# A change to a kernel

A Trainium2 kernel in raw Bass. Each change is traced through the code before it is run; then its result is given, and at the end why.

## The inputs

The reference program's inputs, by name, type and shape:

~~~text
x: float32 [1250, 1024]
src: int32 [20000]
dst: int32 [20000]
L0_gnn_W: float32 [1024, 1024]
L0_gnn_a: float32 [1, 2048]
L0_mix_w_query_left: float32 [1024, 1024]
L0_mix_w_query_right: float32 [1024, 1024]
L0_mix_w_key: float32 [1024, 1024]
L0_mix_w_value: float32 [1024, 1024]
L0_ffn_gate_W: float32 [1024, 8]
L0_ffn_gate_b: float32 [8]
L0_ffn_expert_W: float32 [8, 1024, 1024]
L0_ffn_expert_b: float32 [8, 1024]
~~~

## The kernel

This version passes the check below. Parts that the changes do not touch are left out, as marked.

~~~python
from contextlib import ExitStack
import concourse.bass as bass
from concourse import mybir
def gps_layer(nc, x, src, dst, gnn_W, gnn_a, w_ql, w_qr, w_key, w_value, gate_W, gate_b, expert_W, expert_b, out):
    f32, f32r = mybir.dt.float32, mybir.dt.float32r
    f16, bf16 = mybir.dt.float16, mybir.dt.bfloat16
    i32, i16, u8 = mybir.dt.int32, mybir.dt.int16, mybir.dt.uint8
    ALU, ACT, AX = mybir.AluOpType, mybir.ActivationFunctionType, mybir.AxisListType
    P = 128
    N, D = x.shape
    E = src.shape[0]
    NE = expert_b.shape[0]
    NT = (N + P - 1) // P
    KB = D // P
    HALF = 512
    NH = D // HALF
    MB = HALF // P
    ROWS = [min(P, N - t * P) for t in range(NT)]
    EP = 125
    EC = E // EP
    EH = EC // 2
    assert EP * EC == E
    NB = 7
    MERGE_Q = 9
    NTAB = 2
    CHC = 20
    NCH = EC // CHC
    TILE_CELLS = P * NT * P
    CELLS = NT * TILE_CELLS
    LATER = 1024.0
    assert EC % CHC == 0 and CHC % NTAB == 0 and EP < LATER and CELLS + P < 2 ** 24
# ... lines 32 to 38 stand in the diff
        lo = 0 if not QC else QC[-1][0] + QC[-1][1]
        QC.append((lo, ((N - lo) // (3 - c) + 1) // 2 * 2))
    QW = max(w for _, w in QC)
    assert sum(w for _, w in QC) == N and N % 2 == 0
    base = (nc.sbuf_base + 31) // 32 * 32
    RING, BIG, ACC, RAW, QT, SMALL = 0, 16384, 36864, 47104, 49152, 52224
    ctx = ExitStack()
    with ctx:
        def at(name, word, shape, dt=f32):
            return nc.alloc_sbuf_tensor_at(name, shape, dt, offset=base + 4 * word)
        small_at = [SMALL]
        def small(name, shape, dt=f32):
            words = 1
            for s in shape[1:]:
                words *= s
            if dt == f16:
                words = (words + 1) // 2
            t = at(name, small_at[0], shape, dt)
            small_at[0] += (words + 7) // 8 * 8
            assert base + 4 * small_at[0] <= nc.sbuf_usable_end
            return t
        def sem(name):
            return ctx.enter_context(nc.semaphore(name))
        w_hi = [at(f"w_hi{s}", RING + 8192 * s, [P, KB, HALF], f32r) for s in range(2)]
        w_lo = [at(f"w_lo{s}", RING + 8192 * s + 4096, [P, KB, HALF], f32r) for s in range(2)]
        kv_in = [at(f"kv_in{s}", RING + 8192 * s + 4096, [P, KB, HALF]) for s in range(2)]
        w_raw = at("w_raw", RAW, [P, 2, 2, HALF])
# ... lines 66 to 80 left out
        t_hi = at("t_hi", T0, [P, KB, HALF], f32r)
        t_lo = at("t_lo", T0 + 4096, [P, KB, HALF], f32r)
        kv_out = at("kv_out", T0 + 8192, [P, 4, HALF])
        xt_hi = at("xt_hi", BIG, [P, KB, N], f32r)
        xt_lo = at("xt_lo", BIG + KB * N, [P, KB, N], f32r)
        A = ACC
# ... lines 87 to 89 left out
        X = A + 6144
        qs = at("qs", X, [P, 3, QW])
        xm = at("xm", X + HALF, [P, 2, HALF])
# ... lines 93 to 95 left out
        assert X + 3 * HALF <= CNT and CNT + 2 * NT * P + 2 * P <= QT
        hs = at("hs", X, [P, 4, HALF])
        a_bc = at("a_bc", QT, [P, 2 * D])
        a_junk = at("a_junk", QT + 2 * D, [P, HALF])
# ... lines 100 to 102 left out
        K0 = RING + 12288
        zeros = at("zeros", K0, [P, NT * P])
        src_i = at("src_i", K0 + 1280, [P, 2, EP], i32)
        dst_i = at("dst_i", K0 + 1536, [P, 2, EP], i32)
        src_t = at("src_t", K0 + 1792, [P, 2, EP], i32)
        dst_t = at("dst_t", K0 + 2048, [P, 2, EP], i32)
        key_r = at("key_r", K0 + 2304, [P, 2, P])
        key_t = at("key_t", K0 + 2560, [P, 2, EP])
        ROW_AT = [QT, BIG + 17408]
        rows = [at(f"rows{i}", ROW_AT[i], [P, CHC * EP]) for i in range(2)]
        same = [at(f"same{i}", QT + 2504 + 64 * i, [P, EP], bf16) for i in range(4)]
        key_c = at("key_c", QT + 2760, [P, EC])
        assert NT * P <= 1280 and 2 * P <= 256 and CHC * EP <= 2504 and EP <= 128 and 2760 + EC <= 3072
# ... lines 116 to 119 left out
        assert EP <= 880 and CHC <= 32 and ACC + 2 * NUP <= RAW - 1024
        ATT_N = NT * P
        att_at = [(X + 1536, A + 4096, A + 4096 + ATT_N), (RING, RING + ATT_N, RING + 2 * ATT_N)]
# ... lines 123 to 125 left out
        assert A + 4096 + 2 * ATT_N <= X + HALF and X + 1536 + ATT_N <= CNT
        R2 = RING + 3 * ATT_N
# ... lines 128 to 131 left out
        xg = at("xg", R2 + 9 * D, [P, 2, KB, P])
        R3 = R2 + 11 * D
        gw = at("gw", R3, [P, KB, NE])
        att_sum = at("att_sum", R3 + KB * NE, [P, 2, P])
        att_part = at("att_part", R3 + KB * NE + 2 * P, [P, NT // 2, P])
        assert NT == 10 and R3 + KB * NE + 2 * P + NT // 2 * P <= BIG
        e_hi = [at("e_hi0", BIG, [P, KB, D], f32r), at("e_hi1", RING, [P, KB, D], f32r)]
        NLO = 3
# ... lines 140 to 146 stand in the diff
        lt_hi = at("lt_hi", EX + D, [P, KB, P], f32r)
        lt_lo = at("lt_lo", EX + 2 * D, [P, KB, P], f32r)
        y = at("y", EX + 3 * D, [P, D])
        NBIAS = 4
        assert EX + 6 * D <= RAW
        pad_r = at("pad_r", SMALL - HALF, [P, NE, P], f16)
        pad_c = at("pad_c", EX + 3 * D + HALF, [P, NE, NSLOT], f16)
        G = RAW
        def gate(name, shape, dt=f32):
            nonlocal G
            words = 1
            for d in shape[1:]:
                words *= d
            if dt in (f16, bf16):
                words = (words + 1) // 2
            t = at(name, G, shape, dt)
            G += (words + 7) // 8 * 8
            assert G <= SMALL - HALF
            return t
# ... lines 166 to 184 left out
        p_lo = gate("p_lo", [P, 2, NT], f16)
# ... lines 186 to 190 left out
        io16 = gate("io16", [P, P], f16)
        p_h16 = gate("p_h16", [P, 2, NT], f16)
        tokv16 = gate("tokv16", [P, NT], f16)
        io_mid = at("io_mid", EX, [P, P, NT], f16)
        io_slot = at("io_slot", EX + P * NT // 2, [P, NSLOT, 2 * NT], f16)
        assert P * NT // 2 + NSLOT * NT <= D
        YB = G
        tok_r = gate("tok_r", [P, 2, P, NT], f16)
        tok_c = gate("tok_c", [P, NSLOT, 2 * NT], f16)
        tok_s = gate("tok_s", [P, NSLOT, 2 * NT], bf16)
        tok_w = gate("tok_w", [P, 2 * NT, 3, NSLOT], bf16)
        w_part = gate("w_part", [P, 3, 2 * NT], bf16)
        w_rest = gate("w_rest", [P, 2 * NT])
        yb = at("yb", YB, [P, D])
# ... lines 205 to 211 stand in the diff
        ones = small("ones", [P, P])
        stats = small("stats", [P, 2, 6])
        mvx = small("mvx", [P, 2, 2])
        sdx = small("sdx", [P, 2])
        mv = small("mv", [P, 2])
        mean = small("mean", [P, NT])
        rstd = small("rstd", [P, NT])
        nt1 = small("nt1", [P, 1])
        nt2 = small("nt2", [P, 1])
        al = small("al", [P, NT])
        ar = small("ar", [P, NT])
        rsum = small("rsum", [P, NT])
        SH = small_at[0]
        small_at[0] += 2 * EC
        addr_i = at("addr_i", SH, [P, EC], i32)
# ... lines 227 to 234 left out
        pad_t = at("pad_t", SH + 88, [P, NE])
        out_seen = at("out_seen", SH + 104, [P, NE])
        al2 = small("al2", [P, NH, NT])
        ar2 = small("ar2", [P, NH, NT])
        gb = small("gb", [P, NE])
        w12 = small("w12", [P, 2 * NT])
        bounds = small("bounds", [P, NE + 1], i32)
# ... lines 242 to 249 stand in the diff
        ps = ctx.enter_context(nc.psum_tensor("ps", [P, 8, HALF], f32))
        kv_d = nc.dram_tensor("kv_d", (D, D), f32).ap()
        mix_d = nc.dram_tensor("mix_d", (N, D), f32).ap()
        xn2_d = nc.dram_tensor("xn2_d", (N, D), f32).ap()
        h_d = nc.dram_tensor("h_d", (N, D), f32).ap()
        q_d = nc.dram_tensor("q_d", (D, N), f32).ap()
        al_d = nc.dram_tensor("al_d", (NT * P, 1), f32).ap()
        cnt_d = [nc.dram_tensor(f"cnt_d{i}", (CELLS + P, 1), f32).ap() for i in range(NTAB)]
        key_d = nc.dram_tensor("key_d", (E, 1), f32).ap()
        def half(w, h):
            return w.rearrange("(k p) n -> p k n", p=P)[:, :, h * HALF:(h + 1) * HALF]
# ... lines 261 to 272 left out
        for m in range(KB):
            lo, width = m * P, D - m * P
            cut = [width] if width <= HALF else [HALF, width - HALF]
# ... lines 276 to 282 left out
        XN_PARTS = [[(0, HALF), (HALF, D)]] + [[(0, D)]] * (NT - 1)
# ... lines 284 to 297 left out
        assert sorted(XT_FIRST) == sorted((t, g) for t in XT_ORDER[:XT_AHEAD] for g in range(2))
# ... lines 299 to 313 left out
        phase("Q", [("act", "dve")[i % 2] for i, _ in Q_SEQ])
# ... lines 315 to 337 left out
        def q_job(i, c):
            return first["Q"] + Q_SEQ.index((i, c))
# ... lines 340 to 376 left out
        s_gate_used, s_gate, s_gexp = sem("s_gate_used"), sem("s_gate"), sem("s_gexp")
        s_tri2, s_gtot, s_gtotp, s_toks, s_tokp, s_route = (sem(n) for n in (
            "s_tri2", "s_gtot", "s_gtotp", "s_toks", "s_tokp", "s_route"))
        s_er = [[sem(f"s_er{b}_{k}") for k in range(0, KB, 2)] for b in range(NLO)]
        s_wtab, s_wsum, s_wslot = sem("s_wtab"), sem("s_wsum"), sem("s_wslot")
        s_bias = [sem(f"s_bias{b}") for b in range(NBIAS)]
        s_ehi, s_elo = sem("s_ehi"), sem("s_elo")
# ... lines 384 to 389 stand in the diff
        s_chain = sem("s_chain")
        s_pool = sem("s_pool")
        block = ctx.enter_context(nc.Block())
        ring_free = {2: first["T0"] + KB, 3: first["KV0"] + 4, 4: first["KV0"] + KB, 5: first["T1"] + KB,
                     6: first["KV1"] + 4, 7: first["KV1"] + KB}
        GNN_END = gnn_job[NT - 1] + 3
        FIRST_LO = 4
# ... lines 397 to 408 left out
        assert NCH * CH_JOBS == 3 * KB
        @block.sync
        def _(sp):
# ... lines 412 to 424 left out
            def load_rows(c):
                if c >= 2:
                    sp.wait_ge(s_pos, c - 1)
                sp.dma_start(rows[c % 2][:, :], key_d[c * CHC * EP:(c + 1) * CHC * EP, :].rearrange("n o -> o n").partition_broadcast(P)
                             ).then_inc(s_row[c % 2], 16)
            u = 0
            for _ in range(2):
# ... lines 432 to 442 left out
            for _ in range(2):
# ... lines 444 to 448 left out
            for _ in range(2):
# ... lines 450 to 456 left out
            for h in range(NH):
                for m in range(KB):
# ... lines 459 to 463 left out
                    for _ in range(LOADS[m]):
# ... lines 465 to 469 left out
                    sp.dma_start(kv_d[m * P:(m + 1) * P, h * HALF:(h + 1) * HALF], kv_out[:, m % 4]).then_inc(s_kvs[m % 4], 16)
                if h == 0:
                    for _ in range(UNITS):
# ... lines 473 to 484 left out
            for h in range(NH):
                for t in range(NT):
                    n, w = NT * h + t, ROWS[t]
                    sp.wait_ge(*released(h_job(h, t)))
                    sp.dma_start(h_d[t * P:t * P + w, h * HALF:(h + 1) * HALF], hs[0:w, n % 4, :]).then_inc(s_hst[n % 4], 16)
# ... lines 490 to 516 left out
            def load_residual(j):
# ... lines 518 to 520 left out
                sp.dma_start(xm[0:ROWS[t], j % 2, :], x[t * P:t * P + ROWS[t], h * HALF:(h + 1) * HALF]).then_inc(s_xr[j % 2], 16)
# ... lines 522 to 537 left out
            for t in range(NT):
# ... lines 539 to 543 left out
                for h in range(NH):
                    sp.wait_ge(*released(mix_job(t, h)))
                    j = NH * t + h
                    sp.dma_start(mix_d[t * P:t * P + ROWS[t], h * HALF:(h + 1) * HALF], xm[0:ROWS[t], j % 2, :]).then_inc(s_ms[j % 2], 16)
                    if 1 <= j and j + 1 < NH * NT:
                        load_residual(j + 1)
                if t + 3 < NT:
                    sp.wait_ge(s_full, mix_job(t, 1) + 1)
                    load_tile(t + 3)
# ... lines 553 to 563 stand in the diff
                sp.wait_ge(s_z, t - 1)
                sp.dma_start(al_bc[:, t % 2, :], al_d[t * P:(t + 1) * P, :].rearrange("p o -> o p").partition_broadcast(P)).then_inc(s_alb[t % 2], 16)
            load_target(2)
            for t in range(NT + 1):
                if t < NT:
                    if t >= 2:
                        sp.wait_ge(s_x2s[t % 2], 16 * (t // 2))
                    sp.dma_start(x_in[0:ROWS[t], t % 2, :], mix_d[t * P:t * P + ROWS[t], :]).then_inc(s_mx[t % 2], 16)
# ... lines 572 to 579 left out
                if t == 4:
                    sp.wait_ge(s_full, first["GNN"])
                    load_expert(0, range(MB))
                if t == NT:
                    sp.wait_ge(s_full, GNN_END)
                    load_expert(0, range(MB, KB))
                if t >= 1:
                    i = t - 1
                    sp.wait_ge(s_xn2, NT + i + 1)
                    sp.dma_start(xn2_d[i * P:i * P + ROWS[i], :], xn2[0:ROWS[i], i % 2, :]).then_inc(s_xn2d[i % 2], 16)
                    sp.dma_start(out[i * P:i * P + ROWS[i], :], x_in[0:ROWS[i], i % 2, :]).then_inc(s_x2s[i % 2], 16)
            load_bias(0)
            load_bias(1)
            load_expert(1, range(KB))
            sp.wait_ge(s_gate_used, NT)
            for i in range(2):
# ... lines 596 to 602 stand in the diff
            for e in range(2, NBIAS):
                load_bias(e)
            for e in range(1, NE - 2):
                sp.wait_ge(s_mm, first_block[e] * 3)
                load_expert(e + 2, range(KB), running=e)
                if e + NBIAS - 1 < NE:
                    sp.wait_ge(s_ye, first_block[e] * 2 + 2)
                    load_bias(e + NBIAS - 1)
            for h in range(NH):
                sp.wait_ge(s_sc[h], first_block[NE] * 16 + 16)
            sp.sem_inc(s_passed, 1)
# ... lines 614 to 616 left out
        def _(pool):
            nc.gpsimd.memset(ident[:, :], 0.0).then_inc(s_pool, 1)
            nc.gpsimd.memset(ones[:, :], 1.0).then_inc(s_const, 1)
            pool.wait_ge(s_pool, 1)
            nc.gpsimd.affine_select(out=ident[:, :], in_=ident[:, :], compare_op=ALU.not_equal, fill=1.0,
# ... lines 622 to 636 left out
            for j in range(EC):
# ... lines 638 to 642 left out
                nc.gpsimd.indirect_dma_start(out=cnt_d[i], out_offset=bass.IndirectOffsetOnAxis(ap=addr_i[:, j:j + 1], axis=0),
                                             in_=times[:, j:j + 1], in_offset=None, compute_op=ALU.add).then_inc(s_scat[i], 16)
# ... lines 645 to 667 left out
            for t in range(NT + 2):
# ... lines 669 to 673 left out
                if t == NT:
                    nc.gpsimd.iota(io_mid[:, :, :], [[1, P], [0, NT]], base=0, channel_multiplier=0,
                                   allow_small_or_imprecise_dtypes=True).then_inc(s_iom, 1)
                    nc.gpsimd.iota(io_slot[:, :, :], [[1, NSLOT], [0, 2 * NT]], base=0, channel_multiplier=0,
# ... lines 678 to 698 left out
            pool.wait_ge(s_gpos, 1)
            step(G.tensor_scalar(last_p[:, :], g_cum[:, :], -1.0, float(P), ALU.add, ALU.mult))
            G.tensor_scalar(last_b[:, :], g_cum[:, :], -1.0, None, ALU.add)
            step(G.tensor_tensor(pad_n[:, :], g_pos[:, 0, :], last_p[:, :], ALU.subtract))
            step(G.tensor_scalar(pad_n[:, :], pad_n[:, :], -MID, -1.0, ALU.is_ge, ALU.mult))
            step(G.tensor_tensor(pad_n[:, :], pad_n[:, :], g_mask[:, 0, :], ALU.mult))
            G.tensor_scalar(pad_n[:, :], pad_n[:, :], 1.0, None, ALU.add).then_inc(s_non, 1)
            pool.wait_ge(s_route, 1)
# ... lines 707 to 712 stand in the diff
            step(G.tensor_tensor(pad_at[:, :], pad_pre[:, :], pad_0[:, :], ALU.add))
            step(G.tensor_tensor(pad_at[:, :], pad_at[:, :], last_p[:, :], ALU.subtract))
            step(G.tensor_scalar(pad_ok[:, :], pad_at[:, :], float(P), None, ALU.is_lt))
            step(G.tensor_tensor(pad_ok[:, :], pad_ok[:, :], pad_n[:, :], ALU.mult))
# ... lines 717 to 723 stand in the diff
            for h in range(NH):
# ... lines 725 to 747 stand in the diff
            def split_hi(u):
                c, r = divmod(u, UNITS)
                act.wait_ge(s_raw[u % 2], 16 * (u // 2 + 1))
                if c >= 2 and r == 0 and c in ring_free:
                    act.wait_ge(s_full, ring_free[c])
                nc.scalar.copy(w_hi[c % 2][:, 2 * r:2 * r + 2, :], w_raw[:, u % 2]).then_inc(s_whi, 1)
            def evac(n, dst_ap, rows=P, cols=HALF):
                act.wait_ge(s_full, n + 1)
                i = nc.scalar.copy(dst_ap, ps[0:rows, n % NB, 0:cols])
# ... lines 757 to 763 left out
            for t in range(NT):
                act.wait_ge(s_var, t + 1)
                nc.scalar.activation(sdx[0:ROWS[t], t % 2:t % 2 + 1], mvx[0:ROWS[t], t % 2, 1:2], ACT.Sqrt).then_inc(s_sd, 1)
                for p, (lo, hi) in enumerate(XN_PARTS[t]):
                    act.wait_ge(s_xn, XN_COUNT[t] + p + 1)
                    nc.scalar.copy(xn_hi[0:ROWS[t], t, lo:hi], acc[0:ROWS[t], t, lo:hi]).then_inc(s_xhi, 1)
            u = 0
            for _ in range(2):
                split_hi(u)
                u += 1
            for i, (m, lo, w) in enumerate(G_PIECES):
                off = UPPER[m] + lo - m * P
                evac(first["G"] + i, gu_hi[:, off:off + w], cols=w)
                if i == NB - 1:
                    for _ in range(2):
# ... lines 779 to 782 left out
            for h in range(NH):
                for m in range(KB):
# ... lines 785 to 787 left out
                    for _ in range(splits("T", h, m)):
                        split_hi(u)
                        u += 1
                for m in range(KB):
                    for _ in range(splits("KV", h, m)):
                        split_hi(u)
                        u += 1
            def xt_high(parts):
                for t, g in parts:
# ... lines 797 to 799 left out
                    nc.scalar.copy(xt_hi[:, MB * g:MB * g + MB, t * P:t * P + w],
                                   ps[:, n % NB, :].rearrange("p (b c) -> p b c", c=P)[:, :, 0:w]).then_inc(s_hi, 1)
            xt_high(XT_FIRST)
            def q_hi_split(i):
                act.wait_ge(s_q[i % 3], 16 * (i // 3 + 1))
                w = P if i < NQ else ROWS[i - NQ]
                nc.scalar.copy(q_hi[i % 3][:, :, 0:w], q_in[i % 3][:, :, 0:w]).then_inc(s_qhi, 1)
            for h in range(NH):
                for t in range(NT):
# ... lines 809 to 812 left out
                    evac(h_job(h, t), hs[0:ROWS[t], n % 4, :], rows=ROWS[t])
# ... lines 814 to 823 left out
            for i in range(NQ):
                if 1 <= i and i + 2 < NQ:
                    q_hi_split(i + 2)
                if 1 <= i <= 2 * UNITS:
                    h, r = divmod(i - 1, UNITS)
                    act.wait_ge(s_kvu[i - 1], 16)
                    nc.scalar.copy(w_hi[h][:, 2 * r:2 * r + 2, :], kv_in[h][:, 2 * r:2 * r + 2, :]).then_inc(s_kvhi, 1)
# ... lines 831 to 836 left out
            def h_split(t):
                act.wait_ge(s_x[t], 48)
                nc.scalar.copy(h_hi[0:ROWS[t], t, :], h_in[0:ROWS[t], t, :]).then_inc(s_hhi, 1)
            for t in range(NT):
# ... lines 841 to 847 left out
                if t == NT - 1:
                    act.wait_ge(s_full, mix_job(NT - 3, 1) + 1)
                    act.wait_ge(s_att, 1)
                    nc.scalar.copy(att_hi[0][:, :, :], att[0][:, :, :]).then_inc(s_atthi, 1)
                    h_split(t)
            def nodes_out(i):
# ... lines 854 to 857 left out
                for h in range(NH):
                    n = gnn_half(i, h)
                    act.wait_ge(s_full, n + 1)
                    c = slice(h * HALF, (h + 1) * HALF)
# ... lines 862 to 864 left out
            def gate_in(i):
# ... lines 866 to 868 left out
                for g in range(2):
                    n = tr_job[i] + g
                    act.wait_ge(s_full, n + 1)
                    nc.scalar.copy(xg[:, i % 2, MB * g:MB * g + MB, 0:w],
                                   ps[:, n % NB, :].rearrange("p (b c) -> p b c", c=P)[:, :, 0:w]).then_inc(s_free_act, 1)
            for t in range(NT + 1):
                if 1 <= t < NT:
# ... lines 876 to 878 left out
                    nc.scalar.copy(att_hi[t % 2][:, :, :], att[t % 2][:, :, :]).then_inc(s_atthi, 1)
                if t >= 2:
                    nodes_out(t - 2)
                if t + 1 < NT:
                    act.wait_ge(s_z, t + 2)
                    v = att[(t + 1) % 2][:, :, :]
                    nc.scalar.activation(v, v, ACT.Exp, scale=-1.0).then_inc(s_e, 1)
                if t >= 4:
# ... lines 887 to 894 stand in the diff
                               ps[:, 4 + g, :].rearrange("p (b c) -> p b c", c=P)).then_inc(s_lhi, 1)
            gate_in(NT - 3)
            nodes_out(NT - 1)
            act.wait_ge(s_full, GNN_END)
            expert_hi(0, range(0, 1))
            gate_in(NT - 2)
            expert_hi(0, range(1, FIRST_LO))
# ... lines 902 to 904 left out
            nc.scalar.activation(g_p[:, :, :], g_p[:, :, :], ACT.Exp).then_inc(s_gexp, 1)
            act.wait_ge(s_gate_used, NT)
            for i in range(2):
                act.wait_ge(s_x2s[i], 16 * (NT // 2))
                act.wait_ge(s_xn2d[i], 16 * (NT // 2))
            expert_hi(1, range(FIRST_LO))
            act.wait_ge(s_nonp, 1)
# ... lines 912 to 917 stand in the diff
                if e + 1 < NE:
                    if e >= 1:
                        act.wait_ge(s_mm, first_block[e] * 3)
                    expert_hi(e + 1, range(0 if e else FIRST_LO, AHEAD[e]))
                def left_weighed(i):
                    act.wait_ge(s_sc[0], i * 16 + 16)
                    act.wait_ge(s_ye, i * 2 + 3)
                    act.sem_inc(s_passed, 1)
                    nc.scalar.activation(y[:, 0:HALF], yb[:, 0:HALF], ACT.Copy, scale=w_slot[:, bass.ds(i, 1)]).then_inc(s_y[0], 1)
                with act.Fori(first_block[e], first_block[e + 1]) as i:
# ... lines 928 to 937 left out
        def _(dve):
# ... lines 939 to 953 left out
            def norm_stats(t):
                w, v = ROWS[t], mvx[0:ROWS[t], t % 2, :]
                dve.wait_ge(s_x[t], 16)
                for g in range(2):
                    i = nc.vector.bn_stats(stats[0:w, g, :], acc[0:w, t, g * HALF:(g + 1) * HALF])
# ... lines 959 to 992 left out
            link(V.scalar_tensor_tensor(key_r[j_, :, 0:EP], dst_i[j_, :, :], float(NT * P), src_i[j_, :, :], ALU.mult, ALU.add))
            V.scalar_tensor_tensor(key_r[j_, :, 0:EP], key_t[j_, :, :], float(TILE_CELLS - P), key_r[j_, :, 0:EP],
# ... lines 995 to 999 left out
            for _ in range(2):
# ... lines 1001 to 1004 left out
            for _ in range(2):
# ... lines 1006 to 1017 left out
            def edge_times(job):
# ... lines 1019 to 1021 left out
                for k in range(CUTS[part], CUTS[part + 1]):
# ... lines 1023 to 1025 left out
                    V.scalar_tensor_tensor(same[j % len(same)][:, :], rows[c % 2][:, k * EP:(k + 1) * EP], key_c[:, j:j + 1],
# ... lines 1027 to 1033 left out
            for h in range(NH):
                for m in range(KB):
# ... lines 1036 to 1041 left out
                    for _ in range(splits("T", h, m)):
# ... lines 1043 to 1045 left out
                for m in range(KB):
                    for _ in range(splits("KV", h, m)):
# ... lines 1048 to 1063 left out
            def xt_low(parts):
                for t, g in parts:
# ... lines 1066 to 1070 left out
                    evac_lo(n, xt_lo[:, MB * g:MB * g + MB, t * P:t * P + w],
                            ps[:, n % NB, :].rearrange("p (b c) -> p b c", c=P)[:, :, 0:w],
                            xt_hi[:, MB * g:MB * g + MB, t * P:t * P + w])
# ... lines 1074 to 1082 left out
            for h in range(NH):
                for t in range(NT):
                    w, n = ROWS[t], NT * h + t
                    c = slice(h * HALF, (h + 1) * HALF)
# ... lines 1087 to 1089 left out
                    i = V.tensor_tensor_reduce(out=a_junk[0:w, :], in0=hs[0:w, n % 4, :], in1=a_bc[0:w, D + h * HALF:D + (h + 1) * HALF],
# ... lines 1091 to 1173 left out
            for t in range(NT + 2):
# ... lines 1175 to 1187 left out
                if 2 <= t < NT + 2:
                    pieces = [(NH - 1, slice(0, D))] if i < NT - 1 else [(h, slice(h * HALF, (h + 1) * HALF)) for h in range(NH)]
# ... lines 1190 to 1203 left out
                if 2 <= t < NT + 2:
                    dve.wait_ge(s_x2, i + 1)
                    for g in range(0 if i < NT - 1 else 1, 2):
                        last = nc.vector.bn_stats(stats[0:w, g, :], x2v[:, g * HALF:(g + 1) * HALF])
                    link(last)
                    link(nc.vector.bn_aggr(mv[0:w, :], stats[0:w, :, :].rearrange("p a b -> p (a b)")))
                    nc.vector.tensor_scalar(mv[0:w, 1:2], mv[0:w, 1:2], LN_EPS, None, ALU.add).then_inc(s_var, 1)
                    dve.wait_ge(s_sd, NT + i + 1)
                    link(nc.vector.tensor_tensor(nt1[0:w, :], nt2[0:w, :], nt2[0:w, :], ALU.mult))
                    link(nc.vector.tensor_tensor(nt1[0:w, :], nt1[0:w, :], mv[0:w, 1:2], ALU.mult))
                    link(nc.vector.tensor_scalar(nt1[0:w, :], nt1[0:w, :], -0.5, 1.5, ALU.mult, ALU.add))
                    link(nc.vector.tensor_tensor(nt1[0:w, :], nt1[0:w, :], nt2[0:w, :], ALU.mult))
                    if i >= 2:
                        dve.wait_ge(s_full, tr_job[i - 2] + 2)
# ... lines 1218 to 1232 stand in the diff
            V.tensor_copy(tokv16[:, :], tokv[:, :])
            expert_lo(0, range(FIRST_LO))
            dve.wait_ge(s_gate_used, NT)
            gps = ps[:, 7, 0:NT * NE].rearrange("p (t e) -> p t e", e=NE)
            def over_experts(v):
                return v.unsqueeze(2).to_broadcast([P, NT, NE])
            def over_tiles(v):
                return v.unsqueeze(1).to_broadcast([P, NT, NE])
# ... lines 1241 to 1247 left out
            link(V.tensor_reduce(g_m[:, :], S, AX.X, ALU.max))
            def choose(pick, scores, top):
                link(V.tensor_tensor(g_key[:, :, :], scores, over_experts(top), ALU.is_ge))
                link(V.tensor_tensor(g_key[:, :, :], g_key[:, :, :], over_tiles(rank[:, :]), ALU.mult))
                link(V.tensor_reduce(g_t[:, :], g_key[:, :, :], AX.X, ALU.max))
# ... lines 1253 to 1255 left out
            link(V.tensor_reduce(g_m2[:, :], g_s2[:, :, :], AX.X, ALU.max))
# ... lines 1257 to 1260 left out
            V.tensor_reduce(g_tot[:, :], g_in[:, :, :], AX.X, ALU.add).then_inc(s_gtot, 1)
# ... lines 1262 to 1274 left out
            link(V.scalar_tensor_tensor(g_place[:, :], g_nb[:, :], float(P), ps[:, 7, 0:NE], ALU.mult, ALU.add))
# ... lines 1276 to 1278 left out
            link(V.tensor_reduce(p_f[:, :, :], g_prod[:, :, :, :], AX.X, ALU.add))
            link(V.tensor_scalar(p_hi[:, :, :], p_f[:, :, :], 1.0 / P, ROUND, ALU.mult, ALU.add))
            link(V.tensor_scalar(p_h16[:, :, :], p_hi[:, :, :], -ROUND, None, ALU.add))
            link(V.scalar_tensor_tensor(p_lo[:, :, :], p_h16[:, :, :], -float(P), p_f[:, :, :], ALU.mult, ALU.add))
            def over_slots(v):
                return v.unsqueeze(1).to_broadcast([P, NSLOT, 2 * NT])
# ... lines 1285 to 1288 left out
            for c in range(2):
                last = V.tensor_tensor(tok_c[:, :, c * NT:(c + 1) * NT], tok_s[:, :, c * NT:(c + 1) * NT],
                                       tokv16[:, :].unsqueeze(1).to_broadcast([P, NSLOT, NT]), ALU.mult)
            last.then_inc(s_toks, 1)
            token_rows(1).then_inc(s_toks, 1)
            dve.wait_ge(s_gexp, 1)
            V.tensor_reduce(g_t[:, :], g_p[:, :, :], AX.X, ALU.add)
            V.scalar_tensor_tensor(pad_0[:, :], g_nb[:, :], float(P), ps[:, 7, NE:2 * NE], ALU.mult, ALU.add)
# ... lines 1297 to 1302 stand in the diff
            def block_lo(i, g):
# ... lines 1304 to 1309 stand in the diff
            link(V.scalar_tensor_tensor(both, g_t[:, :].unsqueeze(1).to_broadcast([P, 2, NT]), W_THRES, both, ALU.mult, ALU.max))
            link(V.tensor_tensor(g_t[:, :], w12[:, 0:NT], w12[:, NT:2 * NT], ALU.add))
            link(V.reciprocal(g_t[:, :], g_t[:, :]))
            link(V.scalar_tensor_tensor(g_t[:, :], g_t[:, :], 1.0 / TOPK, valid[:, :], ALU.mult, ALU.mult))
            link(V.tensor_tensor(both, both, g_t[:, :].unsqueeze(1).to_broadcast([P, 2, NT]), ALU.mult))
            link(V.tensor_copy(w_part[:, 0, :], w12[:, :]))
            link(V.tensor_tensor(w_rest[:, :], w12[:, :], w_part[:, 0, :], ALU.subtract))
            link(V.tensor_copy(w_part[:, 1, :], w_rest[:, :]))
            link(V.tensor_tensor(w_rest[:, :], w_rest[:, :], w_part[:, 1, :], ALU.subtract))
            link(V.tensor_copy(w_part[:, 2, :], w_rest[:, :]))
            for j in range(3):
# ... lines 1321 to 1326 stand in the diff
            link(V.tensor_tensor(pad_r[:, :, :], io16[:, :].unsqueeze(1).to_broadcast([P, NE, P]),
                                 pad_at[:, :].unsqueeze(2).to_broadcast([P, NE, P]), ALU.is_equal))
            V.tensor_tensor(pad_c[:, :, :], last_c[:, :, :], pad_t[:, :].unsqueeze(2).to_broadcast([P, NE, NSLOT]), ALU.mult).then_inc(s_pad, 1)
            for g in range(2):
                block_lo(0, g)
            expert_lo(0, range(FIRST_LO, KB))
            dve.wait_ge(s_padp, 1)
            link(V.tensor_tensor(slot_f[:, :], ps[:, 6, 64:64 + NSLOT], slot_f[:, :], ALU.add))
            for h in range(NH):
                V.tensor_scalar(row_of[:, h, :], slot_f[:, :], float(NH), float(h), ALU.mult, ALU.add).then_inc(s_rows, 1)
            dve.wait_ge(s_wsum, 1)
            V.tensor_reduce(w_slot[:, :], ps[:, 7, 0:3 * NSLOT].rearrange("p (j s) -> p s j", j=3), AX.X, ALU.add).then_inc(s_wslot, 1)
            first_block = [0]
            for e in range(NE):
                if e + 1 < NE:
                    expert_lo(e + 1, range(AHEAD[e]))
                first_block.append(dve.value_load(bounds[0:1, e + 1:e + 2], min_val=1, max_val=NBLK))
                dve.wait_ge(s_bias[e % NBIAS], 16 * (e // NBIAS + 1))
                def right_weighed(i):
                    c = slice(HALF, D)
                    dve.wait_ge(s_sc[1], i * 16 + 16)
                    dve.wait_ge(s_ye, i * 2 + 4)
                    V.tensor_scalar(y[:, c], yb[:, c], w_slot[:, bass.ds(i, 1)], None, ALU.mult).then_inc(s_y[1], 1)
                with dve.Fori(first_block[e], first_block[e + 1]) as i:
                    for h in range(NH):
                        c = slice(h * HALF, (h + 1) * HALF)
# ... lines 1353 to 1358 stand in the diff
                        if h == 1 and e < NE - 1:
                            right_weighed(i)
                if e + 1 < NE:
                    expert_lo(e + 1, range(AHEAD[e], KB))
        @block.tensor
        def _(pe):
            def bank_free(n):
# ... lines 1366 to 1381 left out
            for t in range(NT):
                for i in range(NB):
                    m, lo, w = G_PIECES[i]
                    for p, (start, _) in enumerate(XN_PARTS[t]):
# ... lines 1386 to 1394 left out
            def key_columns():
                pe.wait_ge(s_key, 1)
                pe.wait_ge(s_fill, 1)
                for g in range(2):
                    last = nc.tensor.transpose(ps[:, 7, g * EH:(g + 1) * EH], key_r[0:EH, g, :], ident[0:EH, 0:EH])
                last.then_inc(s_keyp, 1)
            pe.wait_ge(s_const, 3)
            for i, keys in enumerate(LOW_BANKS):
                for part, (g, n) in enumerate(((gu_hi, first["LOW"] + 2 * i), (gu_lo, first["LOW"] + 2 * i + 1))):
# ... lines 1404 to 1407 left out
                    for j, (row, col) in enumerate(keys):
                        off = UPPER[col] + (row - col) * P
                        last = nc.tensor.transpose(ps[:, n % NB, j * P:(j + 1) * P], g[:, off:off + P].bitcast(f32), ident[:, :])
# ... lines 1411 to 1417 left out
            for h in range(NH):
# ... lines 1419 to 1431 left out
                for m in range(KB):
                    c = 3 * h + 1 + m // MB
                    if m % MB == 0:
# ... lines 1435 to 1437 left out
                    col = (m % MB) * P
# ... lines 1439 to 1444 left out
            def transposes(n, tile, g, w):
                for b in range(MB):
                    last = nc.tensor.transpose(ps[:, n % NB, b * P:b * P + w], tile[0:w, (MB * g + b) * P:(MB * g + b + 1) * P],
                                               ident[0:w, 0:w])
# ... lines 1449 to 1492 left out
            def gate(i):
                w = ROWS[i]
                if i == 0:
                    pe.wait_ge(s_gw, 32)
                pe.wait_ge(*released(tr_job[i] + 1))
                for k in range(KB):
                    last = nc.tensor.matmul(ps[0:w, 7, i * NE:(i + 1) * NE], xg[:, i % 2, k, 0:w], gw[:, k, :],
                                            start=(k == 0), stop=(k == KB - 1))
                last.then_inc(s_gate_used, 1)
# ... lines 1502 to 1507 left out
            def nodes_half(t, h):
                w, n = ROWS[t], gnn_half(t, h)
                bank_free(n)
                for d in range(NT):
                    r = ROWS[d]
                    last = three(ps[0:w, n % NB, :], att_hi[t % 2][0:r, d, 0:w], att_lo[t % 2][0:r, d, 0:w],
                                 h_hi[0:r, d, h * HALF:(h + 1) * HALF], h_lo[0:r, d, h * HALF:(h + 1) * HALF], d, NT - 1)
# ... lines 1515 to 1547 left out
            first_block = [0] + [pe.value_load(bounds[0:1, e:e + 1], min_val=0, max_val=NBLK) for e in range(1, 6)]
            for c in range(2):
                pe.wait_ge(s_toks, c + 1)
                for t in range(NT):
                    last = nc.tensor.matmul(ps[:, 2, 0:NSLOT], tok_r[:, c, :, t], tok_c[:, :, c * NT + t],
                                            start=(t + c == 0), stop=(t == NT - 1 and c == 1))
            last.then_inc(s_tokp, 1)
            pe.wait_ge(s_non, 1)
            nc.tensor.matmul(ps[:, 6, 0:NE], tri2[:, :], pad_n[:, :], start=True, stop=True).then_inc(s_nonp, 1)
            for e in range(6, NE + 1):
                first_block.append(pe.value_load(bounds[0:1, e:e + 1], min_val=0, max_val=NBLK))
# ... lines 1559 to 1569 stand in the diff
                    last = nc.tensor.matmul(ps[:, 7, 0:3 * NSLOT], tok_r[:, c, :, t],
                                            tok_w[:, c * NT + t, :, :].rearrange("p a b -> p (a b)"),
                                            start=(c + t == 0), stop=(c == 1 and t == NT - 1))
            last.then_inc(s_wsum, 1)
            pe.wait_ge(s_pad, 1)
            for e in range(NE):
                last = nc.tensor.matmul(ps[:, 6, 64:64 + NSLOT], pad_r[:, e, :], pad_c[:, e, :], start=(e == 0), stop=(e == NE - 1))
            last.then_inc(s_padp, 1)
            for e in range(NE):
                with pe.Fori(first_block[e], first_block[e + 1]) as i:
                    for h in range(NH):
                        c = slice(h * HALF, (h + 1) * HALF)
                        pe.wait_ge(s_ye, i * 2 + (1 + h))
                        for k in range(KB):
                            if h == 0 and k % MB == 0:
                                pe.wait_ge(s_llo, i * 2 + (k // MB + 1))
                            if h == 0:
                                pe.wait_ge(s_elo, KB * e + k + 1)
                            last = three(ps[:, h, :], lt_hi[:, k, :], lt_lo[:, k, :], e_hi[e % 2][:, k, c], e_lo[e % NLO][k][:, c],
# ... lines 1589 to 1599 stand in the diff
    import numpy as np
    import concourse.bacc as bacc
    from concourse.bass_utils import run_bass_kernel_spmd
    nc = bacc.Bacc("TRN2", target_bir_lowering=False, num_devices=1)
    arrays, args = {}, []
    for name in _INS:
        a = np.ascontiguousarray(inputs[name])
        arrays["in_" + name] = a
# ... lines 1608 to 1612 left out
~~~

## The check

Each version is built for the chip and then run in the instruction-level simulator with its race detector on. The run must end, and the outputs must be finite and agree with the reference within bounds. A version can fail by a data race, a semaphore race, a deadlock, NaN or inf, wrong values, a read of memory that it has not written, or a refusal by the build. The simulator fills memory that was never written with NaN and refuses most reads of bytes that still belong to an earlier tile.

## Change 1, to the kernel above

~~~diff
--- before.py
+++ after.py
@@ -32,7 +32,10 @@
     NEG_SLOPE, GNN_EPS, LN_EPS, GATE_EPS, W_THRES, TOPK = 0.1, 1e-5, 1e-5, 1e-4, 0.1, 2
     NBLK = (TOPK * N + NE * P) // P
     NSLOT = NBLK + 2
-    AT_ONCE = 3
+    AT_ONCE = 2
+    QD = 32
+    NQD = P // QD
+    QK = D // NQD
     F32_MAX = 3.4028234e38
     QC = []
     for c in range(3):
@@ -140,7 +143,8 @@
         LO_AT = [[BIG + 2 * KB * D + (k + MB) % KB * D for k in range(KB)], [BIG + KB * D + k * D for k in range(KB)],
                  [RING + KB * D + k * D for k in range(KB)]]
         e_lo = [[at(f"e_lo{b}_{k}", LO_AT[b][k], [P, D], f32r) for k in range(KB)] for b in range(NLO)]
-        e_raw = [[at(f"e_raw{b}_{k}", LO_AT[b][k], [P, D]) for k in range(KB)] for b in range(NLO)]
+        e_raw = [[at(f"e_raw{b}_{k}", LO_AT[b][k], [P, 2, D]) for k in range(0, KB, 2)] for b in range(NLO)]
+        assert all(LO_AT[b][k + 1] == LO_AT[b][k] + D for b in range(NLO) for k in range(0, KB, 2))
         assert BIG + 2 * KB * D + MB * D == A and MB * D == 4096
         EX = BIG + 3 * KB * D
         gx = at("gx", EX, [P, D])
@@ -205,7 +209,9 @@
         bias = [at(f"bias{b}", word, [P, D]) for b, word in enumerate((EX + 4 * D, EX + 5 * D, YB + D, RAW + 3 * NT * NE))]
         assert YB + 2 * D <= G and RAW + 3 * NT * NE + D <= YB
         slot_f = gate("slot_f", [P, NSLOT])
-        slot_e = gate("slot_e", [P, NSLOT])
+        quad_of = gate("quad_of", [P, NQD, NSLOT], i32)
+        sel = at("sel", X + HALF, [P, NQD, P], f16)
+        gp = at("gp", RING + (2 * KB - 1) * D, [P, KB, P])
         row_of = at("row_of", RAW + 2 * NT * NE, [P, NH, NSLOT], i32)
         assert NH * NSLOT <= NT * NE
         ident = small("ident", [P, P])
@@ -242,8 +248,10 @@
         tok_of = small("tok_of", [P, NSLOT], i32)
         w_slot = small("w_slot", [P, NSLOT])
         last_c = at("last_c", EX + 3 * D, [P, NE, NSLOT], f16)
-        tok_now = small("tok_now", [P, 1], i32)
-        row_put = small("row_put", [P, NH], i32)
+        tok_now = small("tok_now", [P, NQD, 1], i32)
+        tok_f = small("tok_f", [P, NSLOT], f16)
+        quad = small("quad", [P, 1])
+        row_put = small("row_put", [P, NH, 1], i32)
         hexp = small("hexp", [P, 1])
         rank = small("rank", [P, NE])
         warm = small("warm", [P, 1])
@@ -384,6 +392,7 @@
         s_gx, s_tok, s_tr, s_lhi, s_llo, s_mm, s_ye = (sem(n) for n in (
             "s_gx", "s_tok", "s_tr", "s_lhi", "s_llo", "s_mm", "s_ye"))
         s_passed = sem("s_passed")
+        s_tokf, s_quadp, s_quad, s_gp = sem("s_tokf"), sem("s_quadp"), sem("s_quad"), sem("s_gp")
         s_put, s_y, s_sc = sem("s_put"), [sem(f"s_y{h}") for h in range(2)], [sem(f"s_sc{h}") for h in range(2)]
         s_gpos, s_non, s_nonp, s_pre, s_padt, s_pad, s_padp, s_rows, s_step = (sem(n) for n in (
             "s_gpos", "s_non", "s_nonp", "s_pre", "s_padt", "s_pad", "s_padp", "s_rows", "s_step"))
@@ -553,11 +562,14 @@
             for b in range(2):
                 sp.wait_ge(s_ms[b], 16 * len(range(b, NH * NT, 2)))
             def load_expert(e, rows, running=None):
-                for k in rows:
+                for k in rows[::2]:
                     if running is not None and k == AT_ONCE:
-                        sp.wait_ge(s_gx, first_block[running] * 16 + 32)
+                        sp.wait_ge(s_gx, first_block[running] * 64 + 80)
                     b = e % NLO
-                    sp.dma_start(e_raw[b][k][:, :], expert_W[e, k * P:(k + 1) * P, :]).then_inc(s_er[b][k // 2], 16)
+                    for q in range(NQD):
+                        sp.dma_start(e_raw[b][k // 2][q * QD:(q + 1) * QD, :, :],
+                                     expert_W[e, q * QK + k * QD:q * QK + (k + 2) * QD, :].rearrange("(c i) n -> i c n", i=QD)
+                                     ).then_inc(s_er[b][k // 2], 16)
             def load_bias(e):
                 sp.dma_start(bias[e % NBIAS][:, :], expert_b[e:e + 1, :].partition_broadcast(P)).then_inc(s_bias[e % NBIAS], 16)
             def load_target(t):
@@ -596,7 +608,9 @@
                 sp.wait_ge(s_x2s[i], 16 * (NT // 2))
                 sp.wait_ge(s_xn2d[i], 16 * (NT // 2))
             sp.wait_ge(s_gx, 16)
-            load_expert(2, range(KB))
+            load_expert(2, range(KB - 2))
+            sp.wait_ge(s_tr, 2)
+            load_expert(2, range(KB - 2, KB))
             sp.wait_ge(s_bounds, 1)
             first_block = [sp.value_load(bounds[0:1, e:e + 1], min_val=0, max_val=NBLK) for e in range(NE + 1)]
             sp.wait_ge(s_wslot, 1)
@@ -707,6 +721,11 @@
             def gather_rows(index):
                 nc.gpsimd.indirect_dma_start(out=gx[:, :], out_offset=None, in_=xn2_d,
                                              in_offset=bass.IndirectOffsetOnAxis(ap=index, axis=0)).then_inc(s_gx, 16)
+            def gather_quads(index):
+                for t in range(NQD):
+                    nc.gpsimd.indirect_dma_start(out=gx[:, t * QK:(t + 1) * QK], out_offset=None,
+                                                 in_=xn2_d.rearrange("n (b k) -> (n b) k", b=NQD),
+                                                 in_offset=bass.IndirectOffsetOnAxis(ap=index[t], axis=0)).then_inc(s_gx, 16)
             gather_rows(tok_of[:, 0:1])
             pool.wait_ge(s_non, 1)
             pool.wait_ge(s_pre, 1)
@@ -717,7 +736,8 @@
             G.tensor_tensor(pad_t[:, :], pad_ok[:, :], tokv[:, 0:1].to_broadcast([P, NE]), ALU.mult).then_inc(s_padt, 1)
             blocks = pool.value_load(bounds[0:1, NE:NE + 1], min_val=NE, max_val=NBLK)
             pool.wait_ge(s_tr, 2)
-            gather_rows(tok_of[:, 1:2])
+            pool.wait_ge(s_quad, 1)
+            gather_quads([quad_of[:, t, 1:2] for t in range(NQD)])
             pool.wait_ge(s_rows, NH)
             for h in range(NH):
                 pool.dma_start(out_seen[:, NE // NH * h:NE // NH * (h + 1)], out[0:P, NE // NH * h:NE // NH * (h + 1)]).then_inc(s_sc[h], 16)
@@ -725,23 +745,24 @@
                 pool.wait_ge(s_sc[h], 16)
             with pool.Fori(0, blocks) as i:
                 pool.wait_ge(s_tr, i * 2 + 4)
-                nc.gpsimd.tensor_copy(tok_now[:, :], tok_of[:, bass.ds(i + 2, 1)]).then_inc(s_tok, 1)
+                nc.gpsimd.tensor_copy(tok_now[:, :, :], quad_of[:, :, bass.ds(i + 2, 1)]).then_inc(s_tok, 1)
+                for h in range(NH):
+                    pool.wait_ge(s_sc[h], i * 16 + 16)
+                    pool.sem_inc(s_passed, 1)
+                nc.gpsimd.tensor_copy(row_put[:, :, :], row_of[:, :, bass.ds(i, 1)]).then_inc(s_put, 1)
                 pool.wait_ge(s_tok, i + 1)
                 pool.sem_inc(s_passed, 1)
-                gather_rows(tok_now[:, :])
+                gather_quads([tok_now[:, t, :] for t in range(NQD)])
+                pool.wait_ge(s_put, i + 1)
+                pool.sem_inc(s_passed, 1)
                 for h in range(NH):
                     c = slice(h * HALF, (h + 1) * HALF)
-                    pool.wait_ge(s_sc[h], i * 16 + 16)
-                    pool.sem_inc(s_passed, 1)
-                    nc.gpsimd.tensor_copy(row_put[:, h:h + 1], row_of[:, h, bass.ds(i, 1)]).then_inc(s_put, 1)
-                    pool.wait_ge(s_put, i * 2 + (1 + h))
-                    pool.sem_inc(s_passed, 1)
                     pool.wait_ge(s_y[h], i + 2)
                     pool.sem_inc(s_passed, 1)
                     nc.gpsimd.indirect_dma_start(out=out.rearrange("n (h c) -> (n h) c", h=NH),
-                                                 out_offset=bass.IndirectOffsetOnAxis(ap=row_put[:, h:h + 1], axis=0),
+                                                 out_offset=bass.IndirectOffsetOnAxis(ap=row_put[:, h, :], axis=0),
                                                  in_=y[:, c], in_offset=None, compute_op=ALU.add).then_inc(s_sc[h], 16)
-            pool.wait_ge(s_gx, blocks * 16 + 32)
+            pool.wait_ge(s_gx, blocks * 64 + 80)
             pool.sem_inc(s_passed, 1)
         @block.scalar
         def _(act):
@@ -887,8 +908,8 @@
                     gate_in(t - 4)
             def expert_hi(e, rows):
                 for k in rows:
-                    act.wait_ge(s_er[e % NLO][k // 2], 32 * (e // NLO + 1))
-                    nc.scalar.copy(e_hi[e % 2][:, k, :], e_raw[e % NLO][k][:, :]).then_inc(s_ehi, 1)
+                    act.wait_ge(s_er[e % NLO][k // 2], 16 * NQD * (e // NLO + 1))
+                    nc.scalar.copy(e_hi[e % 2][:, k, :], e_raw[e % NLO][k // 2][:, k % 2, :]).then_inc(s_ehi, 1)
             def block_hi(i, g):
                 act.wait_ge(s_tr, i * 2 + (g + 1))
                 nc.scalar.copy(lt_hi[:, MB * g:MB * g + MB, :],
@@ -912,6 +933,10 @@
             nc.scalar.copy(pad_pre[:, :], ps[:, 6, 0:NE]).then_inc(s_pre, 1)
             act.wait_ge(s_bounds, 1)
             first_block = [act.value_load(bounds[0:1, e:e + 1], min_val=0, max_val=NBLK) for e in range(NE + 1)]
+            act.wait_ge(s_gx, 16)
+            for g in range(2):
+                nc.scalar.copy(gp[:, MB * g:MB * g + MB, :].rearrange("p c (q i) -> p c q i", q=NQD),
+                               gx[:, :].rearrange("p (q c i) -> p c q i", q=NQD, c=KB)[:, MB * g:MB * g + MB, :, :]).then_inc(s_gp, 1)
             for g in range(2):
                 block_hi(0, g)
             for e in range(NE):
@@ -1218,15 +1243,20 @@
                         dve.wait_ge(s_xn2d[i % 2], 16 * (i // 2))
                     nc.vector.tensor_scalar(xn2[0:w, i % 2, :], x2v, mv[0:w, 0:1], nt1[0:w, :],
                                             ALU.subtract, ALU.mult).then_inc(s_xn2, 1)
+                if t == NT - 1:
+                    for q in range(NQD):
+                        V.tensor_copy(sel[:, :, q * QD:(q + 1) * QD], ident[:, :].rearrange("p (t j) -> p t j", t=NQD))
             dve.wait_ge(s_tri2, 5)
             def expert_lo(e, rows):
                 for k in rows:
                     dve.wait_ge(s_ehi, KB * e + k + 1)
-                    V.tensor_tensor(e_lo[e % NLO][k][:, :], e_raw[e % NLO][k][:, :], e_hi[e % 2][:, k, :].bitcast(f32),
+                    V.tensor_tensor(e_lo[e % NLO][k][:, :], e_raw[e % NLO][k // 2][:, k % 2, :], e_hi[e % 2][:, k, :].bitcast(f32),
                                     ALU.subtract).then_inc(s_elo, 1)
             g_one, g_two = g_pick[:, 0], g_pick[:, 1]
             V.memset(sc[:, :, :], 0.0)
             V.memset(g_ends[:, :], 0.0)
+            for q in range(NQD):
+                V.memset(quad[q * QD:(q + 1) * QD, :], float(q))
             V.memset(bounds[:, 0:1], 0)
             link(V.tensor_scalar(valid[:, :], tok[:, :], float(N), None, ALU.is_lt))
             link(V.scalar_tensor_tensor(tokv[:, :], tok[:, :], 1.0, valid[:, :], ALU.add, ALU.mult))
@@ -1297,6 +1327,7 @@
             dve.wait_ge(s_tokp, 1)
             V.tensor_scalar(tok_of[:, :], ps[:, 2, 0:NSLOT], -1.0, 0.0, ALU.add, ALU.max).then_inc(s_route, 1)
             V.tensor_scalar(slot_f[:, :], ps[:, 2, 0:NSLOT], -1.0, None, ALU.add)
+            V.tensor_scalar(tok_f[:, :], ps[:, 2, 0:NSLOT], -1.0, 0.0, ALU.add, ALU.max).then_inc(s_tokf, 1)
             dve.sem_inc(s_ye, 2)
             dve.sem_inc(s_y[0], 1)
             dve.sem_inc(s_y[1], 1)
@@ -1304,6 +1335,9 @@
                 dve.wait_ge(s_lhi, i * 2 + (g + 1))
                 V.tensor_tensor(lt_lo[:, MB * g:MB * g + MB, :], ps[:, 4 + g, :].rearrange("p (b c) -> p b c", c=P),
                                 lt_hi[:, MB * g:MB * g + MB, :].bitcast(f32), ALU.subtract).then_inc(s_llo, 1)
+            def block_turned(g):
+                V.transpose(ps[:, 4 + g, :].rearrange("p (c t j) -> p c t j", c=MB, t=NQD),
+                            gx[:, :].rearrange("p (t c i) -> p c t i", t=NQD, c=KB)[:, MB * g:MB * g + MB, :, :]).then_inc(s_tr, 1)
             both = w12[:, :].rearrange("p (c t) -> p c t", c=2)
             link(V.tensor_tensor(g_prod[:, :, :, :], g_pick[:, :, :, :], g_p[:, :, :].unsqueeze(1).to_broadcast([P, 2, NT, NE]), ALU.mult))
             link(V.tensor_reduce(both, g_prod[:, :, :, :], AX.X, ALU.add))
@@ -1321,6 +1355,9 @@
                 last = V.tensor_tensor(tok_w[:, :, j, :], tok_s[:, :, :].rearrange("p s t -> p t s"),
                                        w_part[:, j, :].unsqueeze(2).to_broadcast([P, 2 * NT, NSLOT]), ALU.mult)
             last.then_inc(s_wtab, 1)
+            dve.wait_ge(s_quadp, 1)
+            V.tensor_scalar(quad_of[:, :, :], ps[:, 3, 0:NQD * NSLOT].rearrange("p (t s) -> p t s", t=NQD), float(NQD), quad[:, 0:1],
+                            ALU.mult, ALU.add).then_inc(s_quad, 1)
             dve.wait_ge(s_padt, 1)
             V.tensor_tensor(last_c[:, :, :], io16[:, 0:NSLOT].unsqueeze(1).to_broadcast([P, NE, NSLOT]),
                             last_b[:, :].unsqueeze(2).to_broadcast([P, NE, NSLOT]), ALU.is_equal)
@@ -1353,6 +1390,10 @@
                         dve.wait_ge(s_y[h], i + 1)
                         dve.wait_ge(s_mm, i * 3 + (1 + 2 * h))
                         V.tensor_tensor(yb[:, c], ps[:, h, :], bias[e % NBIAS][:, c], ALU.add).then_inc(s_ye, 1)
+                        if h == 0:
+                            dve.wait_ge(s_gx, i * 64 + 80)
+                            for g in range(2):
+                                block_turned(g)
                         if h == 1 and e == NE - 1:
                             right_weighed(i)
                         block_lo(i + 1, h)
@@ -1559,11 +1600,18 @@
             def block_transposes(g):
                 for b in range(MB):
                     k = MB * g + b
-                    last = nc.tensor.transpose(ps[:, 4 + g, b * P:(b + 1) * P], gx[:, k * P:(k + 1) * P], ident[:, :])
+                    last = nc.tensor.transpose(ps[:, 4 + g, b * P:(b + 1) * P],
+                                               gp[:, k, :], ident[:, :])
                 last.then_inc(s_tr, 1)
-            pe.wait_ge(s_gx, 16)
             for g in range(2):
+                pe.wait_ge(s_gp, g + 1)
                 block_transposes(g)
+            pe.wait_ge(s_tokf, 1)
+            for t in range(NQD):
+                last = nc.tensor.matmul(ps[:, 3, t * NSLOT:(t + 1) * NSLOT],
+                                        sel[:, t, :], tok_f[:, :],
+                                        start=True, stop=True)
+            last.then_inc(s_quadp, 1)
             pe.wait_ge(s_wtab, 1)
             for c in range(2):
                 for t in range(NT):
@@ -1589,11 +1637,6 @@
                                          k, KB - 1)
                             if k == KB - 1 or (h == 1 and k == MB - 1):
                                 last.then_inc(s_mm, 1)
-                        if h == 0:
-                            pe.wait_ge(s_gx, i * 16 + 32)
-                            pe.wait_ge(s_llo, i * 2 + 2)
-                            for b in range(2):
-                                block_transposes(b)
 _INS = ["x", "src", "dst", "L0_gnn_W", "L0_gnn_a", "L0_mix_w_query_left", "L0_mix_w_query_right", "L0_mix_w_key",
         "L0_mix_w_value", "L0_ffn_gate_W", "L0_ffn_gate_b", "L0_ffn_expert_W", "L0_ffn_expert_b"]
 def kernel(**inputs):
~~~

### Trace

1. Hunks in order.
- Constants: `AT_ONCE` 3 to 2; `QD = 32`, `NQD = 4`, `QK = D // 4`.
- `e_raw` becomes pairs `[P, 2, D]` at the `LO_AT` addresses.
- `slot_e` goes; `quad_of`, `sel` (at `X + HALF`) and `gp` (at `RING + (2*KB-1)*D`) come.
- Small tiles: `tok_now` and `row_put` reshaped, `tok_f` and `quad` added.
- Semaphores `s_tokf, s_quadp, s_quad, s_gp` added.
- SP: `load_expert` uses four DMAs per pair; the expert 2 load is split by `s_tr >= 2`.
- Pool: `gather_quads`, reordered loop, `s_gx` in steps of 64.
- ACT: `expert_hi` counts and views; two copies `gx` to `gp`.
- DVE: `sel`, `quad`, `tok_f`, `quad_of`, `block_turned`.
- PE: first transposes read `gp`; four matmuls into bank 3; the in-loop transposes go.

2. Sizes. `EX + 2*D` is `X`: EX = BIG+24576 = 40960, X = 36864+6144 = 43008, which fits D = 1024, KB = 8, QK = 256. The gate `assert BIG + 2*KB*D + MB*D == A` agrees (16384+16384+4096 = 36864).

3. Weight layout. For chunk k and partition 32q+i the DMA takes row `q*256 + k*32 + i`, from `"(c i) n -> i c n"` with c the pair member. The last is q=3, k=6: rows 960 to 1023, in bounds. Do pairs abut? For b=0, (k+4)%8 gives 4,5 / 6,7 / 0,1 / 2,3; b=1 and 2 are linear. `e_raw[b][k//2][:, k%2, :]` has the address of `e_lo[b][k]`, as the old tile did.

4. Weight counts. Four DMAs of 16 give 64 per pair; ACT waits `16 * NQD * (e // NLO + 1)`: 64 for experts 0 to 2, 128 for 3. All rows passed start even: range(4), range(4,8), range(8), range(6), range(6,8). `rows[::2]` hits k = 2, so `AT_ONCE = 2` still meets its `if`.

5. Does the left operand match? Block 0: `gp[:, k, 32q+i] = gx[:, 256q+32k+i]`, and the PE transpose puts that feature on partition 32q+i. It matches step 3. Later blocks: DVE transposes 32×32 blocks inside a partition quadrant. Input partition 32q+j, columns (t, c, i), goes to output partition 32q+i, columns (c, t, j). So partition 32q+j must hold, at t, features 256q.. of the token in row 32t+j. The gather index for that is token*4+q over `xn2_d` seen as (n b) rows.

6. Is `quad_of` that index? `sel[k, t, 32q+j] = ident[k, 32t+j]`, so the matmul gives `tok_f[32t+j, s]`, then times 4 plus `quad` = q. NT = 10 bounds N at 1280, so fp16 holds the integers and 4N+3 is exact in fp32. The four groups in bank 3 each have start=True; the Trainium skill's PSUM page says this clears bits and not data, and each group is a single matmul on its own columns. The values stand. Width is 4*NSLOT; `NSLOT*NT <= D - 640` bounds NSLOT by 38, so at most 152 columns.

7. Is bank 3 free? Its earlier users are `n % NB` jobs. PE waits `s_gp` 2 (ACT past its evacuations) and `s_tokf` (DVE past its own) before the matmuls. DVE reads it after `s_quadp`. Closed.

8. `sel` at X+512..X+768. `att` copy 0 has hi/lo ending at A+4096+2560 = X+512 and raw starting at X+1536. `xm` was there; SP waits every `s_ms` before the later loads that DVE consumes. `lt_lo` is X..X+1024 and overlaps. It is first written by `block_lo(0, g)`, after DVE's `dve.wait_ge(s_quadp, 1)`, hence after PE read `sel`. Lines 93 to 95 are left out; the asserts place the count tables at CNT >= X+1536.

9. `gp` at RING+15360..16384 is raw/lo chunk 7 of expert 2. SP loads chunks 6,7 only after `s_tr` 2, which follows PE's reads. Before that it held the tails of `att_sum` (15168..15424 for NE = 8) and `att_part`; ACT has waited `s_gate_used` NT, which follows the last nodes. `gp` is wholly written before `s_gp` 2, and PE waits g+1 for each half.

10. Space. The small area, with EC = 160, NE = 8, NSLOT 29: 128+128+16+8+8+8+16+16+8+8+16+16+16 = 392, +320, +24+24+8+24+16 = 808, +32+32+8+8+24 = 912 before; +16+8 = 936 after, 3744 bytes. SMALL is 208896 bytes, total 212640; 208 KiB is 212992, leaving 352 bytes less the base, which is not printed. The gate area grows by about 88 words; its total cannot be formed. This is a residual risk.

11. Prologue order as a cycle? ACT waits `s_nonp`, `s_bounds`, `s_gx` 16, then fills `gp`. PE transposes, `s_tr` = 2, waits `s_tokf`, gives `s_quadp`, waits `s_wtab`. DVE gives `s_tokf` and `s_wtab` before waiting `s_quadp`, then gives `s_quad`, then waits `s_padt`, which Pool gives before waiting `s_tr` and `s_quad`. SP's extra `s_tr` 2 depends on none of its later work. No cycle.

12. `s_gx`: 16 after the first gather, 80 after prologue quads, 80+64(i+1) after Pool trip i. DVE trip 0 waits 80, trip 1 waits 144, last trip B-1 waits 64B+16, reached by Pool trip B-2. The end wait is 64B+80, Pool's total. Four DMAs share the semaphore. Can a later set fill an earlier wait? Pool trip i issues only after `s_tr >= 2i+4`, given after DVE's wait 64i+80, so each set is complete first. SP's `first_block*64+80` names a full set too.

13. `s_tr`: PE gives 2, DVE gives 2 a trip. ACT, Pool and SP thresholds 1 and 2 can only be met by PE, since DVE's first follows `s_gx` 80, after Pool saw 2. At Pool's last trip 2B+2 equals 2+2B.

14. Does moving the `s_sc` waits ahead of the gathers deadlock? DVE trip i needs Pool trip i-1's gathers, which need scatters of trip i-2, which need `s_y[h] >= i`: left and right weighing of block i-2. DVE did the right one in trip i-2, before trip i, and ACT's needs `s_sc[0]` of trip i-3 only. Trip 0: `s_sc` 16 comes from `out_seen`. No cycle.

15. Reuse of `tok_now`: trip i overwrites it after `s_tr` 2i+4, so the old gathers are complete. `row_put` is overwritten after both `s_sc` waits; Pool waits `s_tok` i+1 and `s_put` i+1 before the DMAs read them. Shapes [P,4,1] and [P,2,1] match their sources.

16. Banks 4 and 5: DVE writes block i+1 after its own `block_lo(i, 1)`, which waited `s_lhi`, so ACT's reads of block i are over. DVE writing bank 5 beside ACT reading bank 4 is two banks. `block_lo(i+1, g)` waits `s_lhi`. The guard of `lt_hi` is in ACT's lines 928 to 937, left out; the `s_mm` increment at h 1, k 3 remains. PE's removed waits guarded only its removed transposes; its `s_llo` wait at h=0 remains.

17. Legality. `V.transpose` takes fp32 SBUF to fp32 PSUM, 4-byte writes, 32×32 blocks, as the skill's Vector page describes; fp32 there is not stated either way. `quad` memsets start at 0, 32, 64, 96, and later `link` waits precede its use. ACT's copy has three free dims.

18. Weighing. Layout, counts and reuse all close. The riskiest access is DVE's `block_turned` on `gx` and banks 4/5, closed by `dve.wait_ge(s_gx, i * 64 + 80)`, the earlier `s_lhi` wait and, for DVE's own `block_lo` reads, `dve.wait_ge(s_mm, i * 3 + (1 + 2 * h))` at h = 0, since PE waits for `s_llo` up to `i * 2 + 2` before that increment. What remains is space in the small area and builder acceptance of the 4-D transpose. The forecast is a pass.

Verdict before the run: it passes the check (chance of passing: 77 in 100).

### Result

The version passed the check. It also gave the right result on a Trainium2 chip.

## Why change 1 passed

A near version read memory that it had not written, or went out of bounds:

~~~text
RuntimeError: Attempt to read data for sbuf tensor e_raw0_0_146 (id: 103) accessed memory that's potentially conflicting with
  - e_two0_0_170 (line 51, 
~~~

From that version to this one:

~~~diff
--- before.py
+++ after.py
@@ -144,6 +144,5 @@
                  [RING + KB * D + k * D for k in range(KB)]]
         e_lo = [[at(f"e_lo{b}_{k}", LO_AT[b][k], [P, D], f32r) for k in range(KB)] for b in range(NLO)]
-        e_raw = [[at(f"e_raw{b}_{k}", LO_AT[b][k], [P, D]) for k in range(KB)] for b in range(NLO)]
-        e_two = [[at(f"e_two{b}_{k}", LO_AT[b][k], [P, 2, D]) for k in range(0, KB, 2)] for b in range(NLO)]
+        e_raw = [[at(f"e_raw{b}_{k}", LO_AT[b][k], [P, 2, D]) for k in range(0, KB, 2)] for b in range(NLO)]
         assert all(LO_AT[b][k + 1] == LO_AT[b][k] + D for b in range(NLO) for k in range(0, KB, 2))
         assert BIG + 2 * KB * D + MB * D == A and MB * D == 4096
@@ -569,5 +568,5 @@
                     b = e % NLO
                     for q in range(NQD):
-                        sp.dma_start(e_two[b][k // 2][q * QD:(q + 1) * QD, :, :],
+                        sp.dma_start(e_raw[b][k // 2][q * QD:(q + 1) * QD, :, :],
                                      expert_W[e, q * QK + k * QD:q * QK + (k + 2) * QD, :].rearrange("(c i) n -> i c n", i=QD)
                                      ).then_inc(s_er[b][k // 2], 16)
@@ -911,5 +910,5 @@
                 for k in rows:
                     act.wait_ge(s_er[e % NLO][k // 2], 16 * NQD * (e // NLO + 1))
-                    nc.scalar.copy(e_hi[e % 2][:, k, :], e_raw[e % NLO][k][:, :]).then_inc(s_ehi, 1)
+                    nc.scalar.copy(e_hi[e % 2][:, k, :], e_raw[e % NLO][k // 2][:, k % 2, :]).then_inc(s_ehi, 1)
             def block_hi(i, g):
                 act.wait_ge(s_tr, i * 2 + (g + 1))
@@ -1252,5 +1251,5 @@
                 for k in rows:
                     dve.wait_ge(s_ehi, KB * e + k + 1)
-                    V.tensor_tensor(e_lo[e % NLO][k][:, :], e_raw[e % NLO][k][:, :], e_hi[e % 2][:, k, :].bitcast(f32),
+                    V.tensor_tensor(e_lo[e % NLO][k][:, :], e_raw[e % NLO][k // 2][:, k % 2, :], e_hi[e % 2][:, k, :].bitcast(f32),
                                     ALU.subtract).then_inc(s_elo, 1)
             g_one, g_two = g_pick[:, 0], g_pick[:, 1]
~~~

The easiest place to break is ownership of the expert weight bytes. `e_raw` is now `[P, 2, D]` at `LO_AT[b][k]`. SP writes it with `sp.dma_start(e_raw[b][k // 2][q * QD:(q + 1) * QD, :, :]`, and ACT and DVE read `e_raw[e % NLO][k // 2][:, k % 2, :]`: the same tensor that the DMA filled.

The near version kept `[P, D]` tensors called `e_raw` and loaded through a second set, `e_two`, at the same addresses. Bytes and semaphore counts were equal, but its message says a read of `e_raw0_0` met memory "potentially conflicting with" `e_two0_0`. The reader is likely ACT's `nc.scalar.copy`, since DVE waits for `s_ehi` first. The deciding rule comes from the check's text and the message: bytes belong to the tensor that last wrote them, and an address match does not transfer them. On a chip the near version would move the same bytes (not run).

Elsewhere, one pair takes 4 × 16 = 64, matching `16 * NQD * (e // NLO + 1)`. `dve.wait_ge(s_gx, i * 64 + 80)` names a complete gather set: 16 + 64, then 64 a trip. Pool issues the next set only after `s_tr` reaches `i * 2 + 4`. The index `4 * token + q` fits DVE's 32×32 block transpose.

The trace in hindsight. The forecast was right, resting on steps 3 to 6 and 12 to 16. Step 3 compared addresses of `e_raw` and `e_lo` and never asked under which tensor the DMA writes, which is what the near version got wrong, so that risk was closed only in part.

Step 14 is false: "ACT's needs `s_sc[0]` of trip i-3 only". `left_weighed` for block i-2 also waits for `s_ye` at 2(i-2)+3 = 2i-1, which DVE's h = 0 add in trip i-2 gives; there is still no cycle.

Step 10 used EC = 160, NE = 8 and NSLOT = 29; the build settles the space and the acceptance of the transpose form. Step 17 credits the Vector page with a transpose from SBUF to PSUM. That page gives the 32×32 blocks but lists SBUF as the destination, so the PSUM destination was supported only by the run. The guard of `lt_hi` and the call of `left_weighed` stood in left-out lines.

To carry over. When a change regroups transfers into tiles of a new shape at old addresses, check that each reader uses the same named tensor that the transfer wrote, besides checking that addresses and semaphore counts agree.
